# A change to a kernel

A Trainium2 kernel in raw Bass. Each change is traced through the code before it is run; then its result is given, and at the end why.

## The inputs

The reference program's inputs, by name, type and shape:

~~~text
L0_attn_a_x: float32 [4, 512, 128]
L0_attn_a_W: float32 [400, 128]
L0_attn_b_Wi: float32 [128, 128]
L0_attn_b_Wf: float32 [128, 128]
L0_attn_b_Wg: float32 [128, 128]
L0_attn_b_conv_i: float32 [128, 4]
L0_attn_b_conv_f: float32 [128, 4]
L0_attn_b_g_norm_weight: float32 [128]
L0_attn_b_Wo: float32 [128, 128]
L0_ffn_gate_w: float32 [8, 128]
L0_ffn_expert_bias: float32 [8]
L0_ffn_w1: float32 [8, 128, 352]
L0_ffn_w2: float32 [8, 352, 128]
L0_ffn_w3: float32 [8, 128, 352]
~~~

## The kernel

This version passes the check below. Parts that the changes do not touch are left out, as marked.

~~~python
from contextlib import ExitStack
import concourse.bass as bass
from concourse import mybir
F32 = mybir.dt.float32
BF16 = mybir.dt.bfloat16
I32 = mybir.dt.int32
U32 = mybir.dt.uint32
ALU = mybir.AluOpType
ACT = mybir.ActivationFunctionType
AX = mybir.AxisListType
ADD, SUB, MUL = ALU.add, ALU.subtract, ALU.mult
P = 128
B, T, C = 4, 512, 128
NT = B * T // P
# ... lines 15 to 17 left out
GH = 4
NG = H // GH
GROUPS = B * NG
NE, HID = 8, 352
# ... lines 22 to 43 left out
def block_at(r, i, j):
    if i == j:
        return PLAN.index(("diag", r)), P * j
    if j == 1:
        return PLAN.index(("mid", r - r % 2)), 256 * (r % 2) + P * (i - 2)
    u = PLAN.index(("far", r))
    return (u, P * (i - 1)) if j == 0 else (u, 384)
def build(nc, x, W, Wi, Wf, Wg, conv_i, conv_f, gnw, Wo, gate_w, ebias, w1, w2, w3, out):
# ... lines 52 to 55 left out
    gates_d = nc.dram_tensor("gates", [B, 2, 3, H, T], BF16, kind="Internal").ap()
    yr_d = [nc.dram_tensor(f"token_out{m}", [(HT * TOPK + JOBS) * P, C], F32, kind="Internal").ap() for m in range(4)]
    with ExitStack() as ctx:
# ... lines 59 to 83 left out
        xt = sb("xt", [P, NT, C])
# ... lines 85 to 94 left out
        s_x = [sem(f"s_x{b}") for b in range(B)]
# ... lines 96 to 109 left out
        def link(ins, who="dve"):
            count[who] += 1
            engine, done = own[who]
            ins.then_inc(done, 1)
            engine.wait_ge(done, count[who])
# ... lines 115 to 117 left out
        def norm_number(n, b):
            return b if n == 0 else B + NORMS.index((n, b))
# ... lines 120 to 201 left out
        first = sb("first", [P, NE])
# ... lines 203 to 219 left out
        room = sb("room", [P, (2 * B + B) * T])
        qk = room[:, 0:2 * B * T].rearrange("p (n b t) -> p n b t", n=2, b=B)
        gk = room[0:3 * H, 2 * B * T:3 * B * T].bitcast(BF16).rearrange("r (b n t) -> r b n t", b=B, n=2)
# ... lines 223 to 235 left out
        def key_rows_pool(odd):
            g = nc.gpsimd
            if not odd:
                g.wait_ge(s_std, B)
# ... lines 240 to 244 left out
            g.wait_ge(s_vzp, B)
# ... lines 246 to 260 left out
        mx = asb("mx", [P, B, 2])
        mxa = asb("mxa", [P, B, 2])
        most = asb("most", [4, 3])
        mostd = asb("mostd", [4, 3, 4])
        fs = asb("fs", [P, B])
        feps = asb("feps", [P, B])
# ... lines 267 to 270 left out
        Gt = asb("Gt", [P, B, TB, H])
        Ct = asb("Ct", [P, B, TB, H])
        dec = asb("dec", [P, B, NOFF, H])
        rowf = asb("rowf", [P, B, TB, H])
# ... lines 275 to 306 left out
        s_part = sem("s_part")
# ... lines 308 to 328 left out
        s_xa = sem("s_xa")
        BK_S, BK_D, BK_OFF, BK_DIA, BK_T = 0, 4, 5, 6, 7
        GATE_UNITS = ((0,), (1, 2, 3))
        BOUND_UNITS = ((0,), (1,), (2, 3))
# ... lines 333 to 342 left out
        PARTS = 8
        STORES = 16 * 8
        def proj_sync():
            sp = nc.sync
            for b in range(B):
# ... lines 348 to 389 left out
        def rows_of_sync(b, slot, which, first, n, done):
            sp = nc.sync
            src = parts_d[b % 2, which, first:first + n]
            at = first % 8
            for k in range(3):
                to = (QS, KS)[which][24 * k:24 * k + 24, slot, at:at + n, :]
                pieces = src[:, 0:3] if which == 0 else src[:, k:k + 3]
                sp.dma_start(to, pieces.rearrange("h k d t -> (k d) h t")).then_inc(done, 16)
        def first_stack_sync():
            sp = nc.sync
            sp.wait_ge(s_part, 1)
            store_piece_sync(0, 1, 0)
            store_piece_sync(0, 1, 3)
            sp.wait_ge(s_part, 3)
            store_piece_sync(0, 1, 1)
            store_piece_sync(0, 1, 4)
            sp.wait_ge(s_part, 4)
            store_piece_sync(0, 1, 2)
            sp.wait_ge(s_part, 5)
# ... lines 409 to 412 left out
            sp.wait_ge(s_part, 7)
            store_piece_sync(0, 0, 1)
            sp.wait_ge(s_part, PARTS)
# ... lines 416 to 425 left out
        def stack_sync(n):
            sp, b, half, slot = nc.sync, n // 2, n % 2, n % 2
            if half == 0:
                sp.wait_ge(s_part, PARTS * (b + 1))
# ... lines 430 to 448 left out
        def const_pool():
# ... lines 450 to 469 left out
            for b in range(1, B):
# ... lines 471 to 611 left out
                v.wait_ge(s_gTp, 1)
            left = az[:, t].rearrange("p (b i) h -> p b i h", b=nb)
            parts = G3[:, 0:nb]
            link(v.tensor_copy(parts[:, :, :, 0, :], Gt[:, bs]))
            link(v.tensor_tensor(left, Gt[:, bs], parts[:, :, :, 0, :], SUB))
            link(v.tensor_copy(parts[:, :, :, 1, :], left))
            v.tensor_tensor(parts[:, :, :, 2, :], left, parts[:, :, :, 1, :], SUB).then_inc(s_g3, 1)
        def gate_differences_vector(u):
            v = nc.vector
            bs, nb = unit_batches(u), len(GATE_UNITS[u])
            n = 0
            for i in range(1, TB):
                v.tensor_tensor(dec[:, bs, n:n + i, :], bc(Ct[:, bs, i:i + 1, :], [P, nb, i, H]), Gt[:, bs, 0:i, :], SUB)
                n += i
            v.tensor_tensor(rowf[:, bs, 1:TB, :], Gt[:, bs, 1:TB, :], Ct[:, bs, 1:TB, :], SUB).then_inc(s_dif, 1)
        def gate_rows_vector(b):
            v = nc.vector
            v.wait_ge(s_gTp, b + 1)
            v.tensor_copy(gk[:, b, 0, :], ps[0:3 * H, 7, :]).then_inc(s_gT, 1)
            v.wait_ge(s_gT, b + 1)
            v.tensor_scalar(gk[:, b, 1, :], gk[:, b, 0, :], -1.0, None, MUL).then_inc(s_gpart, 1)
        def bound_vector(b, at):
            v = nc.vector
            n = (1, 0)[at]
            v.wait_ge(s_qk, 2 * b + at + 1)
            v.tensor_reduce(mx[:, b, n:n + 1], qk[:, n, b, :], AX.X, ALU.max, apply_absolute_value=True).then_inc(s_mx, 1)
        def bound_most_vector(u):
            v = nc.vector
            n = 2 * len(BOUND_UNITS[u])
            v.wait_ge(s_mxt, u + 1)
            link(v.tensor_reduce(most[0:n, u:u + 1], ps[0:n, BK_M, 0:P], AX.X, ALU.max))
            v.tensor_scalar(mostd[0:n, u, 0:n], ident[0:n, 0:n], most[0:n, u:u + 1], None, MUL).then_inc(s_most, 1)
        def bound_scale_vector(u):
            v = nc.vector
            first, last = BOUND_UNITS[u][0], BOUND_UNITS[u][-1] + 1
            n = 2 * (last - first)
            v.wait_ge(s_mxa, u + 1)
            own, both = fs[:, first:last], mxa[:, first:last, :]
            link(v.tensor_scalar(both.rearrange("p b n -> p (b n)"), ps[:, BK_M, P:P + n], 1e-8, None, MUL))
            link(v.tensor_tensor(own, both[:, :, 0], both[:, :, 1], MUL))
            link(v.tensor_scalar(own, own, 1e-20, 1e30, ALU.max, ALU.min))
            link(v.reciprocal(own, own))
            link(v.tensor_scalar(own, own, 1.25, 1.0, MUL, ALU.min))
            v.tensor_scalar(feps[:, first:last], own, LOG_EPS, None, MUL).then_inc(s_fs, 1)
        def first_parts_vector(b, n, steps=range(4)):
            v = nc.vector
            pt = part[:, b]
            done = PARTS * b + (0 if n else 4)
            scale = fs[:, b:b + 1]
            for step in steps:
                if step:
                    v.wait_ge(s_part, done + step)
                if step == 0 and n == 1:
                    ins = v.tensor_copy(pt[:, 1, 0, :], qk[:, 1, b, :])
                elif step == 0:
                    ins = v.tensor_scalar(pt[:, 0, 0, :], qk[:, 0, b, :], scale, None, MUL)
                elif step == 1 and n == 1:
                    ins = v.tensor_tensor(rest[:, 1, :], qk[:, 1, b, :], pt[:, 1, 0, :], SUB)
                elif step == 1:
                    ins = v.scalar_tensor_tensor(rest[:, 0, :], qk[:, 0, b, :], scale, pt[:, 0, 0, :], MUL, SUB)
                elif step == 2:
                    ins = v.tensor_copy(pt[:, n, 1, :], rest[:, n, :])
                else:
                    ins = v.tensor_tensor(pt[:, n, 2, :], rest[:, n, :], pt[:, n, 1, :], SUB)
                ins.then_inc(s_part, 1)
        def parts_vector(b, step):
            v = nc.vector
            pt = part[:, b % 2]
# ... lines 680 to 686 stand in the diff
                    ins = v.tensor_tensor(rest[:, 1, :], qk[:, 1, b, :], pt[:, 1, 0, :], SUB)
                ins.then_inc(s_part, 1)
            else:
                v.wait_ge(s_part, done + 6)
                v.tensor_tensor(pt[:, n, 2, :], rest[:, n, :], pt[:, n, 1, :], SUB).then_inc(s_part, 1)
        def parts_scalar(b, step):
            a = nc.scalar
            n, k = (step - 1) % 2, step // 5
            if step == 1:
                a.wait_ge(s_store, STORES * (b - 1))
                a.wait_ge(s_fs, bound_unit(b) + 1)
                a.wait_ge(s_qk, 2 * b + 2)
            if k:
                a.wait_ge(s_part, PARTS * b + 4)
                a.activation(part[:, b % 2, n, 1, :], rest[:, n, :], ACT.Copy).then_inc(s_part, 1)
            elif n == 0:
                a.activation(part[:, b % 2, 0, 0, :], qk[:, 0, b, :], ACT.Copy, scale=fs[:, b:b + 1]).then_inc(s_part, 1)
            else:
                a.activation(part[:, b % 2, 1, 0, :], qk[:, 1, b, :], ACT.Copy).then_inc(s_part, 1)
        def decayed_pool(b, n):
            g = nc.gpsimd
            if n == 0:
                g.wait_ge(s_exp, 2 * unit_of(b) + 2)
                g.wait_ge(s_vz, b + 1)
                if b >= 2:
                    g.wait_ge(s_pv, 2 * NG * (b - 1))
            j = OFF[n][1]
            g.tensor_tensor(vp[:, b % 2, n, :, :], va[:, TB * b + j, :, :],
                            bc(dec[:, b, n, :].unsqueeze(2), [P, H, VW]), MUL).then_inc(s_vp, 1)
# ... lines 716 to 722 stand in the diff
        def at(U, offset, stage):
            G, n = divmod(U - offset, PAIRS)
            if 0 <= G < GROUPS and n == 0:
# ... lines 726 to 738 stand in the diff
            if U in X_SLOTS:
                bank_t_turns.append(X_SLOTS[U])
        bank_t_turns.append(X_SLOTS[PAIRS * GROUPS])
        def bank_t_released(what):
            pe, kind = nc.tensor, what[0]
            if kind == "head":
                pe.wait_ge(s_E, what[1] + 1)
            elif kind == "turn":
                pe.wait_ge(s_xT, norm_number(*what[1:]) + 1)
            elif kind == "gate":
                pe.wait_ge(s_sg, what[1] + 1)
            elif kind == "means":
                pe.wait_ge(s_ms, what[1] + 1)
            else:
                pe.wait_ge({"logits": s_rd, "ranks": s_rk, "number": s_id}[kind], what[1] + 1)
        def diff_before(hh):
            return max((h for h in range(hh) if diff_banks[h] == diff_banks[hh]), default=-1)
        def scores_tensor(G, p):
            pe = nc.tensor
            b, g = divmod(G, NG)
            n, half = 2 * b + g // 2, g % 2
            slot = n % 2
            U = PAIRS * G + p
            if p == 0 and G == 0:
                pe.wait_ge(s_early, 16 * 7)
            elif p == 0 and (half == 0 or G == 1):
                pe.wait_ge(s_stack[slot], stacked(n))
            if p == 0:
                if G < 2:
                    pe.wait_ge(s_ones, G + 1)
                pe.wait_ge(s_keys[G % 2], 16 * (GH if G % 2 else 1) * (G // 2 + 1))
            if U >= 2:
                pe.wait_ge(s_A, U - 1)
            for u in (2 * p, 2 * p + 1):
                kind, r = PLAN[u]
                bank = ps[:, BK_S + 2 * (U % 2) + u % 2, :]
                def block(col, width, r, j, t0):
                    h = 4 * half + r
                    return pe.matmul(bank[:, col:col + width], KS[:, slot, h, P * j:P * j + P],
                                     QS[:, slot, h, t0:t0 + width], start=True, stop=True)
                if kind == "diag":
                    for j in range(TB):
                        ins = block(P * j, P, r, j, P * j)
                elif kind == "far":
                    block(0, 384, r, 0, P)
                    ins = block(384, P, r, 2, 3 * P)
                else:
                    block(0, 256, r, 1, 2 * P)
                    ins = block(256, 256, r + 1, 1, 2 * P)
            ins.then_inc(s_S, 1)
            for r in heads_of(p):
                hh = GH * G + r
                if hh == 0:
                    pe.wait_ge(s_vz, B)
                turn = bank_t_turns.index(("head", hh)) if diff_banks[hh] == BK_T else -1
                if turn == 0:
                    pe.wait_ge(s_fs, len(BOUND_UNITS))
                elif turn > 0:
                    bank_t_released(bank_t_turns[turn - 1])
                elif diff_before(hh) >= 0:
                    pe.wait_ge(s_E, diff_before(hh) + 1)
                h = 4 * half + r
                dst = ps[:, diff_banks[hh], :]
                for j in range(TB):
                    pe.matmul(dst[:, P * j:P * j + P], gate_keys(G, r)[:, P * j:P * j + P], QS[:, slot, h, P * j:P * j + P],
                              start=(j == 0), stop=False, skip_group_check=True)
                pe.matmul(dst, identb[:, :], negmask[:, :, :].rearrange("p j t -> p (j t)"), start=False, stop=True,
                          skip_group_check=True).then_inc(s_D, 1)
# ... lines 807 to 821 left out
        def diagonal_sums_tensor(G):
            pe = nc.tensor
            b, g = divmod(G, NG)
            pe.wait_ge(s_PD, GH * (G + 1))
            for j in range(TB):
                for r in range(GH):
                    u, col = block_at(r, j, j)
                    ins = pe.matmul(ps[32 * r:32 * r + VW, BK_DIA, P * j:P * j + P], va[:, TB * b + j, GH * g + r, :],
                                    PP[:, G % 2, u, col:col + P], start=(j == 0), stop=False, skip_group_check=True)
            ins.then_inc(s_pv, 1)
        def turn_sums_tensor(G):
            pe = nc.tensor
            pe.wait_ge(s_O, G + 1)
            for k in range(7):
                bank, at = (BK_OFF, P * k) if k < 3 else (BK_DIA, P * (k - 3))
                ins = pe.transpose(ps[:, bank, at:at + P], OT[:, k, :], ident[:, :])
            ins.then_inc(s_OT, 1)
        def heads_tensor():
            pe = nc.tensor
            pe.wait_ge(s_fill, 64)
            pe.wait_ge(s_const, 8)
            for U in range(LAST):
                if U < PAIRS * GROUPS:
                    scores_tensor(*divmod(U, PAIRS))
                at(U, AT_OFF, off_sums_tensor)
                at(U, AT_DIA, diagonal_sums_tensor)
                at(U, AT_TURN, turn_sums_tensor)
                if U == FRONT['totals']:
                    gate_sums_tensor(1)
                if U in FRONT['rows']:
                    gate_turn_tensor(FRONT['rows'][U])
                if U == FRONT['most']:
                    bound_turn_tensor(2)
                if U == FRONT['scale']:
                    bound_spread_tensor(2)
                prepare_heads_tensor(U)
                if U in TAIL:
                    job_tensor(TAIL.index(U))
        def heads_vector():
            v = nc.vector
            for U in range(LAST):
                if U < PAIRS * GROUPS:
                    v.wait_ge(s_S, U + 1)
                    if U >= 3:
                        v.wait_ge(s_Q, U - 2)
                    bank = BK_S + 2 * (U % 2)
                    v.tensor_scalar(A[:, U % 3, :].bitcast(I32), ps[:, bank:bank + 2, :].rearrange("p k t -> p (k t)").bitcast(I32),
                                    0x7fffffff, None, ALU.bitwise_and).then_inc(s_A, 1)
                at(U, AT_TURN, combine_vector)
                b, k = divmod(U, PAIRS * NG)
                if U == FRONT['totals'] - 1:
                    gate_logs_vector(1)
                if U == FRONT['totals']:
                    gate_totals_vector(1)
                if U == FRONT['parts']:
                    gate_parts_vector(1)
                if U in FRONT['rows']:
                    gate_rows_vector(FRONT['rows'][U])
                if U == FRONT['differences']:
                    gate_differences_vector(1)
                if U in FRONT['bounds']:
                    for n in range(2):
                        bound_vector(FRONT['bounds'][U], n)
                if U == FRONT['most']:
                    bound_most_vector(2)
                if U == FRONT['scale']:
                    bound_scale_vector(2)
                if U in FRONT['clear']:
# ... lines 890 to 899 stand in the diff
        def combine_vector(G):
            v = nc.vector
            b, g = divmod(G, NG)
            v.wait_ge(s_OT, G + 1)
            far, near = (ps[:, bank, :].rearrange("p (k r c) -> p k r c", r=GH, c=32)[:, :, :, 0:VW] for bank in (BK_OFF, BK_DIA))
            hs = slice(GH * g, GH * g + GH)
            v.tensor_tensor(tmp[:], far[:, 0:3], bc(rowf[:, b, 1:TB, hs].unsqueeze(3), [P, 3, GH, VW]), MUL).then_inc(s_Y, 1)
            link(v.tensor_copy(YS[:, 0, hs, :], near[:, 0]))
            v.wait_ge(s_Y, 2 * G + 1)
            v.tensor_tensor(YS[:, 1:TB, hs, :], near[:, 1:4], tmp[:], ADD).then_inc(s_Y, 1)
            v.wait_ge(s_Y, 2 * G + 2)
            if g == NG - 1 and b == B - 1:
                for n in range(3):
                    normal_vector(b, n)
        def normal_vector(b, n):
            v = nc.vector
            if n == 0:
                link(v.reciprocal(rn[:, :, :], YS[:, :, :, HS]))
            if n == 1:
                link(v.tensor_tensor(YS[:, :, :, 0:HS], YS[:, :, :, 0:HS], bc(rn[:, :, :].unsqueeze(3), [P, TB, H, HS]), MUL))
            if n == 2:
                xb = xt[:, TB * b:TB * b + TB, :].rearrange("p t (h d) -> p t h d", h=H)
                v.tensor_tensor(xb, xb, YS[:, :, :, 0:HS], ADD).then_inc(s_xa, 1)
                v.wait_ge(s_xa, b + 1)
        def square_scalar(G, p):
            a = nc.scalar
            U = PAIRS * G + p
            a.wait_ge(s_A, U + 1)
            if p == 0 and G % NG == 0:
                a.wait_ge(s_fs, bound_unit(G // NG) + 1)
            if G >= 2 and p == 0:
                a.wait_ge(s_pv, 2 * (G - 1))
            a.activation(PP[:, G % 2, 2 * p:2 * p + 2, :].rearrange("p k t -> p (k t)"), A[:, U % 3, :], ACT.Square,
                         bias=feps[:, G // NG:G // NG + 1]).then_inc(s_Q, 1)
        def gate_scalar(G, r):
            a = nc.scalar
            hh = GH * G + r
            a.wait_ge(s_D, hh + 1)
            if hh >= 4:
                a.wait_ge(s_PD, hh - 3)
            a.activation(E[:, hh % 4, :], ps[:, diff_banks[hh], :], ACT.Exp).then_inc(s_E, 1)
        def take_sums_scalar(G):
            a = nc.scalar
            a.wait_ge(s_pv, 2 * G + 2)
            if G:
                a.wait_ge(s_OT, G)
            a.activation(OT[:, :, :].rearrange("p k t -> p (k t)"), ps[:, BK_OFF:BK_DIA + 1, :].rearrange("p k t -> p (k t)")[:, P:1024],
                         ACT.Copy).then_inc(s_O, 1)
        def heads_scalar():
            a = nc.scalar
            for U in range(LAST):
                prepare_heads_scalar(U, True)
                if U < PAIRS * GROUPS:
                    G, p = divmod(U, PAIRS)
                    for r in heads_of(p):
                        gate_scalar(G, r)
                    square_scalar(G, p)
# ... lines 957 to 964 stand in the diff
                    job_scalar(TAIL.index(U))
        def heads_pool():
            g = nc.gpsimd
            for G in range(GROUPS):
                for r in range(GH):
                    u = PLAN.index(("diag", r))
                    hh = GH * G + r
                    g.wait_ge(s_E, hh + 1)
                    g.wait_ge(s_Q, PAIRS * G + u // 2 + 1)
                    w = PP[:, G % 2, u, :]
                    g.tensor_tensor(w, w, E[:, hh % 4, :], MUL).then_inc(s_PD, 1)
                    prepare_heads_pool(hh)
                    n = GH * (G % NG) + r - GH - 2
                    if 0 <= n < NOFF and G // NG + 1 < B:
                        decayed_pool(G // NG + 1, n)
        att.close()
        turned = sb("turned", [P, 2, 4, P])
        silu = sb("silu", [P, 2, HID])
        hid = sb("hid", [P, 2, HP])
        ysb = sb("ysb", [P, OUTS, C])
        win = sb("win", [P, 3, C])
        wout = sb("wout", [P, C])
        gn = sb("gn", [P, 1])
        gnh = sb("gnh", [P, 1])
        cw = sb("cw", [P, 2, CONV_K])
        yb = sb("yb", [P, 2, TB, TOPK, C])
        th = sb("th", [P, 2, T])
        fg = sb("fg", [P, 2, T])
        si = sb("si", [P, 2, T])
        sg = sb("sg", [P, 2, T])
        ui = sb("ui", [P, 2, T])
        rec = sb("rec", [P, 2, T])
        osq = sb("osq", [P, 2, T])
        og = sb("og", [P, 2, T])
        msq = sb("msq", [P, B, TB])
        rms = sb("rms", [P, B, TB])
        s_ww = sem("s_ww")
        s_lgp = sem("s_lgp")
        s_rd = sem("s_rd")
        s_re = sem("s_re")
        s_M = sem("s_M")
        s_rank = sem("s_rank")
        s_rk = sem("s_rk")
        s_scaled = sem("s_scaled")
        s_xs = sem("s_xs")
        s_in = sem("s_in")
        s_eq = sem("s_eq")
        s_wts = sem("s_wts")
        s_lane = sem("s_lane")
        s_idp = sem("s_idp")
        s_id = sem("s_id")
        s_job = sem("s_job")
        s_row = [sem(f"s_row{k}") for k in range(ROWS)]
        s_tp = sem("s_tp")
        s_t = sem("s_t")
        s_AB = sem("s_AB")
        s_silu = sem("s_silu")
        s_hid = sem("s_hid")
        s_yp = sem("s_yp")
        s_y = sem("s_y")
        s_ret = [sem(f"s_ret{k}") for k in range(OUTS)]
        s_back = [sem("s_back0"), sem("s_back1")]
        s_xm = sem("s_xm")
        s_wh = sem("s_wh")
        s_tap = sem("s_tap")
        s_cf = sem("s_cf")
        s_fg = sem("s_fg")
        s_ci = sem("s_ci")
        s_gnh = sem("s_gnh")
        s_raw = sem("s_raw")
        s_th = sem("s_th")
        s_si = sem("s_si")
        s_sg = sem("s_sg")
        s_u = sem("s_u")
        s_rec = sem("s_rec")
        s_og = sem("s_og")
        s_sq = sem("s_sq")
        s_ho = sem("s_ho")
        s_ms = sem("s_ms")
        s_rt = sem("s_rt")
# ... lines 1045 to 1057 stand in the diff
        def later(first, scale):
            at = {'add x': (0, 1), 'stats x': (1, 2), 'apply x': (2, 3), 'turn x': (3, 4), 'project': (4, 6), 'taps': (4, 6),
                  'conv f': (4, 7), 'tanh': (5, 8), 'conv i': (5, 8), 'gate': (5, 8), 'silu': (6, 9), 'recur': (6, 9),
                  'squares': (7, 10), 'finish': (8, 10), 'means': (8, 10), 'out': (10, 11),
                  'stats y': (10, 12), 'apply y': (11, 13), 'turn y': (12, 14),
                  'logits': 15, 'softmax': 15, 'exp': 15, 'top': 16, 'first': 16, 'second': 17, 'ranks': 18, 'weigh': 17,
                  'scale': scale, 'slots': 18, 'spread': 19, 'lanes': (19, 20), 'number': 20, 'ids': 20, 'experts': 20,
                  'root x': (-2, -1), 'rms': (6, 8), 'root y': (8, 10)}
            return {k: tuple(n + first for n in slots) if type(slots) is tuple else slots + first for k, slots in at.items()}
        IN_LATER = {1: later(3, (17, 18)), 2: later(1, (18, 19))}
        LAST_SLOT = {0: JOBS, 1: 24, 2: JOBS, 3: JOBS}
        ADDS_IN_LAST = (4, 5)
        X_USES = [("turn", 1, 0), ("turn", 1, 1), ("logits", 0), ("ranks", 0), ("number", 0), ("turn", 1, 2), ("turn", 1, 3),
                  ("logits", 1), ("ranks", 1), ("number", 1)]
        for m in (1, 2):
            X_USES += [("turn", 2, 2 * m - 2), ("turn", 2, 2 * m - 1), ("gate", 2 * m - 2), ("gate", 2 * m - 1), ("means", 2 * m - 2), ("means", 2 * m - 1),
                       ("turn", 3, 2 * m - 2), ("turn", 3, 2 * m - 1), ("logits", m + 1), ("ranks", m + 1), ("number", m + 1)]
        def bank_x_tensor(*which):
            if which in bank_t_turns:
                bank_t_released(bank_t_turns[bank_t_turns.index(which) - 1])
            else:
                bank_t_released(X_USES[X_USES.index(which) - 1])
        def turn_x_tensor(n, b):
            bank_x_tensor("turn", n, b)
            turn_tensor(n, b, BK_X)
        def weights_sync():
            sp = nc.sync
            sp.wait_ge(s_part, PARTS * B)
            sp.wait_ge(s_store, STORES * B)
            sp.dma_start(w13[:, :, 0, 0:HID], w1.rearrange("e c h -> c e h")).then_inc(s_ww, 16)
            sp.dma_start(w13[:, :, 1, 0:HID], w3.rearrange("e c h -> c e h")).then_inc(s_ww, 16)
            for k, (h0, hw) in enumerate(HC):
                sp.dma_start(w2s[0:hw, :, k, :], w2[:, h0:h0 + hw, :].rearrange("e p c -> p e c")).then_inc(s_ww, 16)
        def prepare_tensor(m, stage):
            pe = nc.tensor
            n, hf = 1 + 2 * (m // 2), m % 2
            if stage == "logits":
                pe.wait_ge(s_xT, norm_number(n, 2 * hf + 1) + 1)
                bank_x_tensor("logits", m)
                for i in range(HT):
                    ii = HT * hf + i
                    ins = pe.matmul(ps[:, BK_X, NE * i:NE * i + NE], xT[:, P * ii:P * ii + P], gwT[:, :], start=True, stop=True)
                ins.then_inc(s_lgp, 1)
            if stage == "ranks":
                pe.wait_ge(s_M, m + 1)
                bank_x_tensor("ranks", m)
                flat = chosen[:].rearrange("p t e -> p (t e)")
                pe.matmul(ps[:, BK_X, 0:64], trib[:, :], flat, start=True, stop=True)
                pe.matmul(ps[:, BK_X, 64:128], onesb[:, :], flat, start=True, stop=True).then_inc(s_rank, 1)
            if stage == "number":
                bank_x_tensor("number", m)
                pe.wait_ge(s_in, 2 * (m + 1))
                for r in range(TOPK * HT):
                    if r % HT == 0:
                        pe.wait_ge(s_lane, TOPK * m + r // HT + 1)
                    ins = pe.matmul(ps[:, BK_X, 0:2 * JOBS], inlane[:, r, :], injobid[:, r, :, :].rearrange("p n j -> p (n j)"),
                                    start=(r == 0), stop=(r == TOPK * HT - 1))
                ins.then_inc(s_idp, 1)
        def prepare_scalar(m, stage):
            a = nc.scalar
            if stage == "exp":
                a.wait_ge(s_rd, m + 1)
                a.activation(L8[:], L8[:], ACT.Exp).then_inc(s_re, 1)
            if stage == "high":
                a.wait_ge(s_eq, m + 1)
                a.activation(injobid[:, :, 0, :], injob[:], ACT.Copy, scale=idhi[:, 0:1]).then_inc(s_in, 1)
        def scale_scalar(m, part2):
            a = nc.scalar
# ... lines 1126 to 1131 left out
        def prepare_vector(m, stage):
# ... lines 1133 to 1140 left out
            if stage == "softmax":
# ... lines 1142 to 1148 left out
            if stage == "top":
# ... lines 1150 to 1154 left out
            for k in range(TOPK):
                if stage != ("first", "second")[k]:
# ... lines 1157 to 1166 left out
            if stage == "weigh":
                link(v.tensor_tensor(Q16[:], oh[:], both(L8[:]), MUL))
                v.tensor_reduce(wts[:], Q16[:], AX.X, ADD).then_inc(s_wts, 1)
                v.wait_ge(s_wts, m + 1)
            if stage == "slots":
                v.wait_ge(s_rank, m + 1)
                rank = ps[:, BK_X, 0:64].rearrange("p (t e) -> p t e", e=NE)
                tot = ps[:, BK_X, 64:128].rearrange("p (t e) -> p e t", e=NE)
                link(v.tensor_copy(totE[:], tot))
                link(v.tensor_tensor_scan(cumE[:].rearrange("p e t -> p (e t)"), carry1[:].rearrange("p e t -> p (e t)"),
                                          totE[:].rearrange("p e t -> p (e t)"), 0.0, MUL, ADD))
                link(v.tensor_tensor(cmp16[:], bc(cumE[:, :, HT - 1:HT], [P, NE, HT]), bc(io128[:, :].unsqueeze(1), [P, NE, HT]), ALU.is_gt))
                link(v.tensor_reduce(tiles[:, :], cmp16[:], AX.X, ADD))
                link(v.tensor_tensor_scan(ends[:, :], ones[:, 0:NE], tiles[:, :], 0.0, MUL, ADD))
                link(v.tensor_tensor(first[:, :], ends[:, :], tiles[:, :], SUB))
                link(v.tensor_tensor(cumE[:], cumE[:], totE[:], SUB))
                link(v.scalar_tensor_tensor(cumE[:], bc(first[:, :].unsqueeze(2), [P, NE, HT]), float(P), cumE[:], MUL, ADD))
                v.tensor_tensor(base[:], rank, cumE[:].rearrange("p e t -> p t e"), ADD).then_inc(s_rk, 1)
                v.wait_ge(s_rk, m + 1)
            if stage == "spread":
                link(v.tensor_tensor(Q16[:], oh[:], both(base[:]), MUL))
                link(v.tensor_reduce(slotf[:], Q16[:], AX.X, ADD))
                link(v.tensor_copy(sloti[:], slotf[:]))
                link(v.tensor_scalar(jobi[:], sloti[:], 7, None, ALU.logical_shift_right))
                link(v.tensor_copy(jobof[:], jobi[:]))
                link(v.scalar_tensor_tensor(lane[:], jobof[:], -float(P), slotf[:], MUL, ADD))
            if stage == "spread2":
                flat = jobof[:].rearrange("p k t -> p (k t)")
                wide = [P, TOPK * HT, JOBS]
                v.tensor_tensor(injob[:], bc(iojob[:, :].unsqueeze(1), wide), bc(flat.unsqueeze(2), wide), ALU.is_equal).then_inc(s_eq, 1)
                v.wait_ge(s_eq, m + 1)
                v.tensor_tensor(injobid[:, :, 1, :], injob[:], bc(idlo[:].rearrange("p k t -> p (k t)").unsqueeze(2), wide), MUL).then_inc(s_in, 1)
            for k in range(TOPK):
                if stage != f"lanes{k}":
                    continue
                half = [P, HT, P]
                v.tensor_tensor(inlane[:, HT * k:HT * k + HT, :], bc(iolane[:, :].unsqueeze(1), half),
                                bc(lane[:, k, :].unsqueeze(2), half), ALU.is_equal).then_inc(s_lane, 1)
            if stage == "ids":
                v.wait_ge(s_idp, m + 1)
                link(v.tensor_copy(idh[:, :], ps[:, BK_X, 0:JOBS]))
                link(v.tensor_tensor(idf[:, :], ps[:, BK_X, JOBS:2 * JOBS], idh[:, :], ADD))
                link(v.scalar_tensor_tensor(padf[:, :], idf[:, :], 0.0, idpad[:, :], ALU.is_equal, MUL))
                link(v.scalar_tensor_tensor(idf[:, :], idf[:, :], -float(TOPK * HT), padf[:, :], ADD, ADD))
                link(v.tensor_copy(id_out[:, hf, :], idf[:, :]))
                v.tensor_scalar(id_in[:, hf, :], idf[:, :], float(TOPK * HT * P - 1), None, ALU.min).then_inc(s_id, 1)
            if stage == "experts":
                link(v.tensor_tensor(cmpj[:], bc(iojob[:, :].unsqueeze(2), [P, JOBS, NE]), bc(ends[:, :].unsqueeze(1), [P, JOBS, NE]), ALU.is_ge))
                link(v.tensor_reduce(jobf[:, :], cmpj[:], AX.X, ADD))
                link(v.tensor_scalar(jobf[:, :], jobf[:, :], float(NE - 1), None, ALU.min))
                v.tensor_copy(job_expert[:, hf, :], jobf[:, :]).then_inc(s_job, 1)
        VECTOR_STAGES = ("softmax", "top", "first", "second", "weigh", "slots", "spread", "spread2", "lanes0", "lanes1", "ids", "experts")
        def prepare_heads_tensor(U):
            for b in range(3):
                if U == IN_HEADS[f"turn{b}"]:
                    turn_x_tensor(1, b)
            for stage in ("logits", "ranks", "number"):
                if U == IN_HEADS[stage]:
                    prepare_tensor(0, stage)
        def prepare_heads_scalar(U, exp):
            if exp and U == IN_HEADS["exp"]:
                prepare_scalar(0, "exp")
            if exp and U == IN_HEADS["high"] + 1:
                prepare_scalar(0, "high")
            for b in range(3):
                if not exp and U in IN_HEADS[f"apply{b}"]:
                    norm_scalar(b, IN_HEADS[f"apply{b}"].index(U))
            for k in range(2):
# ... lines 1235 to 1241 stand in the diff
                if U == IN_HEADS[f"sums{b}"]:
                    norm_sums(1, b)
                if U == IN_HEADS[f"moments{b}"]:
                    norm_moments(1, b)
            for stage in VECTOR_STAGES:
                if U == IN_HEADS[stage]:
                    prepare_vector(0, stage)
        def prepare_heads_pool(hh):
            if hh in ROOTS_IN_HEADS:
                norm_root(1, ROOTS_IN_HEADS[hh])
            if hh >= FIRST_FETCH:
                gather_pool(hh - FIRST_FETCH)
        def scaled_sync(m):
            sp = nc.sync
            flat = xs_d[m].rearrange("(p i k) c -> p i k c", p=P, i=HT)
            for k in range(2):
                sp.wait_ge(s_scaled, 2 * m + k + 1)
                sp.dma_start(flat[:, TB * k:TB * k + TB], xs[:, TB * k:TB * k + TB]).then_inc(s_xs, 16)
        def gather_pool(J):
            g = nc.gpsimd
            m, s = divmod(J, JOBS)
            if s == 0:
                g.wait_ge(s_id, m + 1)
                g.wait_ge(s_xs, 32 * (m + 1))
            if J == 0:
                g.wait_ge(s_store, STORES * B)
            if J >= ROWS:
                g.wait_ge(s_tp, turns(J - ROWS))
            g.indirect_dma_start(rows[:, J % ROWS, :], None, xs_d[m],
                                 bass.IndirectOffsetOnAxis(ap=id_in[:, m % 2, s:s + 1], axis=0)).then_inc(s_row[J % ROWS], 16)
        def return_pool(J):
            g = nc.gpsimd
            m, s = divmod(J, JOBS)
            g.wait_ge(s_y, J + 1)
            g.indirect_dma_start(yr_d[m], bass.IndirectOffsetOnAxis(ap=id_out[:, m % 2, s:s + 1], axis=0),
                                 ysb[:, J % OUTS, :], None).then_inc(s_ret[J % OUTS], 16)
        def back_sync(layer, b):
            sp = nc.sync
            m, q = 2 * layer + b // 2, 4 * layer + b
            if b % 2 == 0:
                for k in range(OUTS):
                    sp.wait_ge(s_ret[k], 16 * len(range(k, JOBS * (m + 1), OUTS)))
            if q >= 2:
                sp.wait_ge(s_xm, q - 1)
            src = yr_d[m][0:HT * TOPK * P, :].rearrange("(p i k) c -> p i k c", p=P, i=HT)
            sp.dma_start(yb[:, b % 2], src[:, TB * (b % 2):TB * (b % 2) + TB]).then_inc(s_back[b % 2], 16)
        def add_vector(layer, b):
            v = nc.vector
            v.wait_ge(s_back[b % 2], 16 * (2 * layer + b // 2 + 1))
            y = yb[:, b % 2]
            link(v.tensor_tensor(y[:, :, 0, :], y[:, :, 0, :], y[:, :, 1, :], ADD))
            v.tensor_tensor(xt[:, batch(b), :], xt[:, batch(b), :], y[:, :, 0, :], ADD).then_inc(s_xm, 1)
        def steps(m, t):
            return (JOBS + 3) * m + t + 3
        def turns(J):
            m, s = divmod(J, JOBS)
            return steps(m, s - 2)
        def turn_tensor_step(m, t):
            pe = nc.tensor
            n = steps(m, t)
            if n >= 2:
                pe.wait_ge(s_t, n - 1)
            if 0 <= t - 1 < JOBS:
                J = JOBS * m + t - 1
                pe.wait_ge(s_hid, J + 1)
                for c in range(len(HC)):
                    ins = pe.transpose(ps[:, BK_R, P * c:P * c + P], hid[:, J % 2, P * c:P * c + P], ident[:, :])
            if t + 2 < JOBS:
# ... lines 1310 to 1323 left out
        experts = {}
        def load_expert(J):
            m, s = divmod(J, JOBS)
            experts[J] = nc.tensor.value_load(job_expert[0:1, m % 2, s:s + 1], min_val=0, max_val=NE - 1)
        def up_tensor(J):
# ... lines 1329 to 1333 left out
            e = experts[J]
# ... lines 1335 to 1343 left out
        def down_tensor(J):
# ... lines 1345 to 1347 left out
            e = experts[J]
# ... lines 1349 to 1378 left out
        def between_tensor(m, s):
            if m == 0:
                if s == IN_FIRST["turn"]:
                    turn_x_tensor(1, 3)
                at = IN_FIRST
            elif m < 3:
                at = IN_LATER[m]
                for k in range(2):
                    b = 2 * m - 2 + k
                    if s == at["turn x"][k]:
                        turn_x_tensor(2, b)
                for k in range(2):
# ... lines 1391 to 1395 left out
                    if s == at["turn y"][k]:
# ... lines 1397 to 1399 left out
            for stage in ("logits", "ranks", "number"):
# ... lines 1401 to 1431 left out
        def between_scalar(m, s):
            if m == 0:
                at = IN_FIRST
                if s == at["turn"]:
                    turn_scalar(1, 3, BK_X)
            elif m < 3:
                at = IN_LATER[m]
                for k in range(2):
# ... lines 1440 to 1444 left out
                    if s == at["turn x"][k]:
                        turn_scalar(2, b, BK_X)
                for k in range(2):
# ... lines 1448 to 1452 left out
                    if s == at["turn y"][k]:
# ... lines 1454 to 1456 left out
            if s == at["exp"]:
                prepare_scalar(m + 1, "exp")
            if s == at["spread"]:
                prepare_scalar(m + 1, "high")
# ... lines 1461 to 1482 left out
        def between_vector(m, s):
# ... lines 1484 to 1526 left out
            for stage in VECTOR_STAGES:
                place = at["spread"] if stage == "spread2" else at["lanes"][int(stage[-1])] if stage[:-1] == "lanes" else at[stage]
# ... lines 1529 to 1569 left out
        def conv_vector(b, k):
            v = nc.vector
            bank, to, done = ((BK_F, fg, s_cf), (BK_I, ui, s_ci))[k]
# ... lines 1573 to 1578 left out
            ins.then_inc(done, 1)
# ... lines 1580 to 1671 left out
        def _(sp):
# ... lines 1673 to 1675 left out
            for n in range(1, 2 * B):
                if n == 2 * B - 1:
# ... lines 1678 to 1688 left out
            for b in range(B):
                back_sync(1, b)
                if b % 2:
                    for b2 in (b - 1, b):
                        sp.wait_ge(s_xm, B + b2 + 1)
                        sp.dma_start(out_rows[:, batch(b2), :], xt[:, batch(b2), :]).then_inc(s_out, 16)
            sp.wait_ge(s_out, 16 * B)
# ... lines 1696 to 1781 left out
def kernel(**inputs):
# ... lines 1783 to 1792 left out
    args.append(nc.dram_tensor("out_0_dram", (B, T, C), F32, kind="ExternalOutput").ap())
# ... lines 1794 to 1796 left out
~~~

## The check

Each version is built for the chip and then run in the instruction-level simulator with its race detector on. The run must end, and the outputs must be finite and agree with the reference within bounds. A version can fail by a data race, a semaphore race, a deadlock, NaN or inf, wrong values, a read of memory that it has not written, or a refusal by the build. The simulator fills memory that was never written with NaN and refuses most reads of bytes that still belong to an earlier tile.

## Change 1, to the kernel above

~~~diff
--- before.py
+++ after.py
@@ -680,7 +680,7 @@
             done = PARTS * b
             n = (step - 1) % 2
             if step in (3, 4):
-                v.wait_ge(s_part, done + 2)
+                v.wait_ge(s_part, done + (1, 3)[step - 3])
                 if n == 0:
                     ins = v.scalar_tensor_tensor(rest[:, 0, :], qk[:, 0, b, :], fs[:, b:b + 1], pt[:, 0, 0, :], MUL, SUB)
                 else:
@@ -716,7 +716,9 @@
         AT_OFF, AT_DIA = PAIRS + 3, PAIRS + 4
         AT_TAKE, AT_TURN = PAIRS + 3, 2 * PAIRS + 1
         LAST = PAIRS * (GROUPS + 1) + 4
-        AT_NORMAL = (8, 9, 10)
+        AT_NORMAL = {7: (0, 1), 8: (2,)}
+        PARTS_SCALAR = {1: 1, 2: 2, 8: 5, 9: 6}
+        PARTS_VECTOR = {4: 3, 5: 4, 12: 7, 13: 8}
         FRONT = {'totals': 1, 'parts': 2, 'rows': {3: 1, 4: 2, 5: 3}, 'differences': 6, 'clear': {1: 5, 3: 6},
                  'bounds': {5: 2, 6: 3}, 'most': 7, 'scale': 8}
         T_STARTS = 10
@@ -726,13 +728,13 @@
                 stage(G)
         def heads_of(p):
             return [PLAN[u][1] for u in (2 * p, 2 * p + 1) if PLAN[u][0] == "diag"]
-        X_SLOTS = {37: ("turn", 1, 0), 57: ("turn", 1, 1), 58: ("logits", 0), 64: ("ranks", 0), 69: ("number", 0), 80: ("turn", 1, 2)}
-        X_HELD = (37, 38, 57, 58, 59, 60, 64, 65, 66, 69, 70, 71)
+        X_SLOTS = {44: ("turn", 1, 0), 54: ("turn", 1, 1), 56: ("logits", 0), 63: ("ranks", 0), 69: ("number", 0), 80: ("turn", 1, 2)}
+        X_HELD = (55, 56, 57, 58, 62, 63, 64, 65, 68, 69, 70, 71, 72)
         diff_banks, bank_t_turns = [], []
         for U in range(PAIRS * GROUPS):
             for r in heads_of(U % PAIRS):
                 hh = len(diff_banks)
-                other = U >= T_STARTS and U not in X_HELD and (hh == 0 or diff_banks[-1] == BK_D)
+                other = U >= T_STARTS and U not in X_HELD and diff_banks[-1] == BK_D
                 diff_banks.append(BK_T if other else BK_D)
                 if other:
                     bank_t_turns.append(("head", hh))
@@ -890,10 +892,11 @@
                     if U == 1:
                         v.wait_ge(s_vz, B)
                     v.memset(ps[:, FRONT['clear'][U], :], 0.0).then_inc(s_zb, 1)
-                if 0 < b < B - 1 and k in (3, 4, 7, 8):
-                    parts_vector(b + 1, k)
+                if 0 < b < B - 1 and k in PARTS_VECTOR:
+                    parts_vector(b + 1, PARTS_VECTOR[k])
                 if b and k in AT_NORMAL:
-                    normal_vector(b - 1, AT_NORMAL.index(k))
+                    for n in AT_NORMAL[k]:
+                        normal_vector(b - 1, n)
                 prepare_heads_vector(U)
                 if U in TAIL:
                     job_vector(TAIL.index(U))
@@ -957,8 +960,8 @@
                 b, k = divmod(U, PAIRS * NG)
                 if U == FRONT['differences'] + 1:
                     decays_scalar(1)
-                if 0 < b < B - 1 and k in (1, 2, 5, 6):
-                    parts_scalar(b + 1, k)
+                if 0 < b < B - 1 and k in PARTS_SCALAR:
+                    parts_scalar(b + 1, PARTS_SCALAR[k])
                 at(U, AT_TAKE, take_sums_scalar)
                 prepare_heads_scalar(U, False)
                 if U in TAIL:
@@ -1045,13 +1048,13 @@
         s_xr = sem("s_xr")
         BK_A, BK_B, BK_R, BK_Y, BK_F, BK_I, BK_X = 0, 1, 3, 4, 5, 6, 7
         TAIL = [81, 83, 85, 87]
-        IN_HEADS = {'sums0': 31, 'moments0': 32, 'apply0': (34, 35), 'turn0': 37, 'sums1': 51, 'moments1': 52, 'apply1': (54, 55),
-                    'turn1': 57, 'logits': 58,
-                    'softmax': 59, 'exp': 60, 'top': 61, 'first': 62, 'second': 63, 'ranks': 64, 'weigh': 64, 'scale0': 65,
-                    'scale1': 66, 'slots': 65, 'spread': 66, 'spread2': 67, 'high': 67, 'lanes0': 67, 'lanes1': 68, 'number': 69,
-                    'ids': 70, 'experts': 71, 'sums2': 71, 'moments2': 73, 'apply2': (77, 78), 'turn2': 80}
+        IN_HEADS = {'sums0': 31, 'moments0': 32, 'apply0': (34, 39), 'turn0': 44, 'sums1': 48, 'moments1': 49, 'apply1': (50, 51),
+                    'turn1': 54, 'logits': 56, 'softmax': 57, 'exp': 58, 'top': 59, 'first': 60, 'second': 61, 'ranks': 63, 'weigh': 61,
+                    'scale0': 62,
+                    'scale1': 63, 'slots': 63, 'spread': 64, 'spread2': 65, 'high': 65, 'lanes0': 66, 'lanes1': 67, 'number': 69,
+                    'ids': 71, 'experts': 72, 'sums2': 70, 'moments2': 73, 'apply2': (77, 78), 'turn2': 80}
         FIRST_FETCH = 58
-        ROOTS_IN_HEADS = {26: 0, 42: 1, 59: 2}
+        ROOTS_IN_HEADS = {26: 0, 39: 1, 59: 2}
         IN_FIRST = {'stats': 4, 'apply': 5, 'turn': 6, 'logits': 7, 'softmax': 8, 'exp': 8, 'top': 9, 'first': 10, 'second': 11,
                     'ranks': 12, 'weigh': 12, 'scale': (12, 13), 'slots': 13, 'spread': 14, 'lanes': (15, 16), 'number': 17,
                     'ids': 17, 'experts': 18, 'taps': 19}
@@ -1235,7 +1238,7 @@
                 if exp and U == IN_HEADS[f"scale{k}"]:
                     scale_scalar(0, k)
             for b in range(3):
-                if not exp and U + 1 == IN_HEADS[f"turn{b}"]:
+                if not exp and U + (2 if b < 2 else 1) == IN_HEADS[f"turn{b}"]:
                     turn_scalar(1, b, BK_X)
         def prepare_heads_vector(U):
             for b in range(3):
~~~

### Trace

1. Hunks in order.
- `parts_vector`: the wait of steps 3 and 4 becomes `done+1` and `done+3` (semaphore `s_part`, buffers `part`, `rest`).
- `AT_NORMAL` becomes a dict; `PARTS_SCALAR` and `PARTS_VECTOR` map unit offsets k to steps.
- `X_SLOTS`, `X_HELD`: new turns of PSUM bank 7; `hh == 0 or` is dropped.
- `heads_vector`, `heads_scalar`: use the dicts.
- `IN_HEADS`, `ROOTS_IN_HEADS`: new places for norm and routing work.
- `turn_scalar` runs two units before `turn{b}` for b<2, formerly one.

2. Sizes. `n = 2 * b + g // 2` and `half = g % 2` with two slots a batch give NG=4, so GROUPS=16. `X_SLOTS[PAIRS * GROUPS]` must exist and 80 is the key, so PAIRS=5, 20 units a batch, `AT_DIA`=9, `AT_TURN`=11. PLAN itself is left out; which pairs hold the diagonal units is not printed.

3. `s_part`, batch 2 (done=16), built in units 20 to 39. Scalar step 1 at U=21 gives 17, step 2 at U=22 one more. Vector step 3 at U=24 waits 17 and reads `pt[:,0,0]`, `qk` and `fs`. Could 17 be met by something other than step 1? Step 2 follows step 1 on ScalarE, whose queue is strict FIFO, and vector has not incremented yet; step 1 must be among the increments. Its own waits on `s_fs` and `s_qk` 2b+2 cover the other operands.

4. Step 4 at U=25 waits 19. Before it only steps 1, 2 and 3 can increment, because scalar step 5 waits `PARTS * b + 4`. So 19 needs all three, and `pt[:,1,0]` is written. Steps 2 and 3 are unordered, but the wait takes their full total, so neither order matters. Step 5 at U=28 waits 20, step 6 gives 22, vector steps 7 and 8 at U=32, 33 wait 22. The count ends at 24, which `stack_sync` awaits as `PARTS * (b + 1)`.

5. Does `rest` get overwritten early? Step 3 of batch 3 runs at U=44; `rest` of batch 2 was last read by scalar steps 5 and 6 (covered by the vector's wait at `done + 6`) and by vector steps 7 and 8 (covered by the waits of `combine_vector(5)` at U=36, on later instructions of VectorE). Batch 3's `part` slot is guarded by `a.wait_ge(s_store, STORES * (b - 1))`. The later finish delays stores, while U=40 is the first use of batch 2: parts done at U=33 still precede it, with no cycle visible.

6. Normalisation. For b=1, `combine_vector(7)` runs at U=35+11=46; normal 0 and 1 at U=47, normal 2 at U=48; `combine_vector(8)` overwrites `YS` at U=51. Batches 0 and 2 give 26/27/28/31 and 66/67/68/71. Normal 0 and 1 end in `link`, so the back-to-back pair is ordered; the Trainium skill says that the DRAIN after every DVE op does not make a same-engine read-after-write safe, and the link supplies the semaphore. `sums1` at U=48 follows `normal_vector` in the loop body, after `v.wait_ge(s_xa, b + 1)`; `sums0` at 31 and `sums2` at 70 come later still.

7. Root of batch 1 on Pool at hh=39, after `s_PD` reaches 40. The body of `norm_root` is left out; presumably it needs moments at vector U=49. Can vector reach U=49 with Pool held? Scores of U=49 belong to G=9; gates there need `s_PD` at most 36, and the diagonal sums at U=49 are G=8, needing 36. The next ones, G=9 at U=54, need 40. No cycle. `apply1` at 50, 51 comes after.

8. The scalar turn. At U=42 scalar runs `turn_scalar(1,0,BK_X)`, which must await the tensor's turn at U=44. Can tensor reach the end of U=44 with scalar held after its U=42 square? Scores need `s_A` 43, that is vector U=42, which needs `s_Q` 40: met. `diagonal_sums_tensor(7)` at 44 needs `s_PD` 32, whose gates lie in units below 40. `turn_sums_tensor(6)` at 41 needs `take_sums_scalar(6)` at U=38. `apply0` at (34,39) is before 42. Parts step 2 at U=42 precedes the turn in the body.

9. Remaining there: heads at U=43 and 44, and the last head on bank 7. A head on bank 7 in unit 43 or 44 would need `s_E` from scalar beyond its block, a deadlock. `X_HELD` no longer covers the turn's own unit. Four diagonals in five pairs: with one each in pairs 0 to 3, alternation from hh=8 puts even hh on bank 7. Then hh=34 (U=42) is the last on bank 7, its exponent precedes the turn on scalar; hh=35 at U=43 takes bank D after hh=33; U=44 has none. Choosing 44 and 54, both pair 4, with a two-unit lead fits exactly that layout. With a diagonal in pair 4 it might not. PLAN's line is left out, so this stays the open risk.

10. Turn 1: tensor 54, scalar 52. Same pattern: hh=42 at U=52 is the last on bank 7, `diagonal_sums_tensor(9)` at 54 needs `s_PD` 40, which Pool increments before its root. `apply1` ends at 51. No new obstacle.

11. Bank 7 afterwards, under that layout. Units 55 to 58 are held, so logits at 56 follow the turn directly. Softmax at vector 57 reads; hh=48 at U=60 takes bank 7 after `s_rd`. Ranks at 63 follow hh=48 through `s_E` 49; slots at vector 63 wait `s_rank`. Held 62 to 65; hh=53 at U=66 waits `s_rk`. Number at 69 follows hh=53; ids at vector 71; hh=59 at U=73 waits `s_id`. Each release is made at an earlier unit on the other engine, so accesses to bank 7 are chained by semaphores.

12. Routing order. Second and weigh share U=61 in `VECTOR_STAGES` order, as `later` places both at 17. Scales at 62, 63 follow `s_wts` of 61. Spread 64, spread2 65, scalar high at 66 waiting `s_eq`, lanes 66 and 67, number 69 waiting `s_in` 2 and `s_lane` 2. The waits inside top, first and second are left out.

13. Pool's first gather at hh=58 waits `s_id`, now vector U=71. With Pool held, `s_PD` is 59. `combine_vector(12)` at 71 needs diagonal sums G=12 at U=69, `s_PD` 52; gates through U=71 need at most 56. It closes.

14. `hh == 0 or` dropped: `U >= T_STARTS` fails first for the empty list, so no index error arises.

15. Weighing: no printed line gives a race or a wrong count. The riskiest access is the bank 7 turn at U=44, guarded by `bank_t_released` and consistent with the scalar lead only if no head on bank 7 falls in unit 43 or 44; the choice of slots points that way. A pass is forecast, a deadlock there being the main alternative.

Verdict before the run: it passes the check (chance of passing: 77 in 100).

### Result

The version failed with a data race.

~~~text
RaceCondition: Single-core race (core 0)
READ(xt) without proper synchronization with prior op WRITE(xt) which is DVE instruction #373, but this READ is only synchronized with DVE instructions through #371.
Prior Instruction I-11155 : DVE TensorTensor out=[dt.float32@xt_set+1536:[[2048, 128], [1, 512]]] in=[dt.float32@xt_set+1536:[[2048, 128], [1, 512]], dt.float32@YS_set:[[576, 128], [9, 64], [1, 8]]] op=AluOpType.add  update:S[s_xa]++1
Current Instruction I-11162 : DVE BNStats wait:S[s_xa]>=4 out=[dt.float32@st6_set+72:[[96, 128], [1, 6]]] in=[dt.float32@xt_set+1536:[[2048, 128], [1, 128]]] 
~~~

## Trying a fix

The message says that a BNStats of `xt` at +1536, batch 3, waits `s_xa` >= 4, yet the add into those bytes, DVE #373, is not covered. With `LAST` = 5 * 17 + 4 = 89, `divmod(U, PAIRS * NG)` gives b = 4, k = 7 and 8 at U = 87 and 88. `combine_vector(15)` at U = 86 has already run all three steps of `normal_vector(3, n)` and made the fourth increment. The old tuple reached only k = 8 there, a harmless second reciprocal. `AT_NORMAL = {7: (0, 1), 8: (2,)}` now repeats all three: batch 3 is added twice, and the second add makes the fifth increment, which no wait for 4 covers. A repair can bound the loop's call to batches below the last; a wait for 5 would leave the doubled sum. The parts dictionaries already have `0 < b < B - 1`.

~~~diff
--- before.py
+++ after.py
@@ -895,5 +895,5 @@
                 if 0 < b < B - 1 and k in PARTS_VECTOR:
                     parts_vector(b + 1, PARTS_VECTOR[k])
-                if b and k in AT_NORMAL:
+                if 0 < b < B and k in AT_NORMAL:
                     for n in AT_NORMAL[k]:
                         normal_vector(b - 1, n)
~~~

The bound keeps the calls for batches 0 to 2 at the change's new places and leaves batch 3 to `combine_vector`, so `s_xa` ends at 4 and the BNStats wait covers the only add. The dropped reciprocal's `link` counted itself, so later counts follow. The risk is a second fault hidden behind this one, in left-out norm or routing code or in the values; the run had come to the end of the heads phase on VectorE, which makes that less likely. Chance of passing: 88 in 100.

The patched version passed the check.

The run confirms that bounding the call removes the race and that the values then agree; the patched version was not run on a chip. The patch cures the fault and adds no wait. It gives up nothing of the change. "The doubled sum" is inexact: the repeated multiply scales `YS` by `rn` a second time, so the second add puts in a different term from the first. The printed code shows no other place to mend. No run tested the other hunks alone, so none is proven singly.

## Why change 1 failed

The rule is the message's: a read needs synchronisation with the prior write, and an absolute wait orders only the increments that it needs. Before the change the loop's own add for batch 3 would have fallen at U = 90, past the last unit, 88, so the add ran once a batch. A chip would be harmed: the code adds a surplus term to `xt` in any order.

The trace in hindsight. Step 6 went wrong. It ran the normalisation for batches 1, 0 and 2 ("Batches 0 and 2 give 26/27/28/31 and 66/67/68/71") and stopped there. It never ran the last trips of `for U in range(LAST)`, nor the tail call in `combine_vector`. It also used `v.wait_ge(s_xa, b + 1)` as a closing line; that holds only where the add runs once per batch. Step 15's "no printed line gives a race or a wrong count" is false for the same reason: `LAST`, the new `AT_NORMAL`, the guard and the tail call are all printed.

In the earlier kernel the repeated reciprocal read column `HS`, which the multiply on `0:HS` leaves alone, so `rn` came out the same.

The deadlock that steps 9 and 15 kept open did not appear: the patched version keeps those bank 7 places and passes.

To carry over. When stages move earlier in a loop with tail units past the last batch, run the guard for those tail units too and check whether a separate tail call already did the work. A repeated increment leaves an absolute `wait_ge` already satisfied, so it no longer orders the repeated write.
